# A change to a kernel

A Trainium2 kernel in Tile for eight cores. Each change is traced through the code before it is run; then its result is given, and at the end why.

## The inputs

From the reference program:

~~~python
kernel_name = 'mk_macaron_d1_jaxref_r8_884b83'
~~~

The reference program's inputs, by name, type and shape, before any split over the cores:

~~~text
L0_attn_hidden_states: bfloat16 [8, 512, 128]
L0_attn_Wq: bfloat16 [128, 128]
L0_attn_bq: bfloat16 [128]
L0_attn_Wk: bfloat16 [128, 128]
L0_attn_bk: bfloat16 [128]
L0_attn_Wv: bfloat16 [128, 128]
L0_attn_bv: bfloat16 [128]
L0_attn_Wo: bfloat16 [128, 128]
L0_attn_bo: bfloat16 [128]
L0_attn_memory_keys: bfloat16 [1, 4096, 128]
L0_attn_memory_values: bfloat16 [1, 4096, 128]
L0_attn_memory_age: bfloat16 [1, 4096]
L0_ffn_gate_w: bfloat16 [8, 128]
L0_ffn_expert_bias: bfloat16 [8]
L0_ffn_w_up: bfloat16 [8, 176, 128]
L0_ffn_w_down: bfloat16 [8, 128, 176]
L0_ffn_shared_w_up: bfloat16 [176, 128]
L0_ffn_shared_w_down: bfloat16 [128, 176]
~~~

## The kernel

This version passes the check below.

~~~python
import concourse.tile as tile
from concourse import bass, mybir
from concourse.masks import make_identity
F32 = mybir.dt.float32
BF = mybir.dt.bfloat16
ACTF = mybir.ActivationFunctionType
ALU = mybir.AluOpType
AX = mybir.AxisListType
P = 128
NT = 4
D = 128
NU = 14
MC = 32
SCALE = 128.0 ** -0.5
def input_shard_spec():
    return {"L0_attn_hidden_states": (("core_a", "core_b", "hbm"), None, None)}
def kernel(tc, ins, outs):
    nc = tc.nc
    out = outs[0]
    groups = [(0, 2), (2, 2)]
    x_in = ins["L0_attn_hidden_states"]
    with (
        tc.sbuf_pool(name="const", bufs=1) as cst,
        tc.sbuf_pool(name="work", bufs=2) as wk,
        tc.psum_pool(name="ps", bufs=1) as ps,
    ):
        xt = cst.tile([P, NT, D], BF, name="xt")
        nc.sync.dma_start(out=xt[:], in_=x_in[0].rearrange("(p t) d -> p t d", p=P))
        wuA = cst.tile([P, 8, D], BF, name="wuA")
        nc.scalar.dma_start(out=wuA[:], in_=ins["L0_ffn_w_up"][:, 0:128, :].rearrange("e h d -> h e d"))
        gw = cst.tile([8, D], BF, name="gw")
        nc.sync.dma_start(out=gw[:], in_=ins["L0_ffn_gate_w"][:, :])
        wsu = cst.tile([88, 2, D], BF, name="wsu")
        nc.sync.dma_start(out=wsu[:], in_=ins["L0_ffn_shared_w_up"].rearrange("(p c) d -> p c d", c=2))
        wuB = cst.tile([P, 4, D], BF, name="wuB")
        nc.gpsimd.memset(wuB[:], 0.0)
        wu2 = ins["L0_ffn_w_up"][:, 128:176, :].rearrange("(k a) h d -> a h k d", a=2)
        for a in range(2):
            nc.scalar.dma_start(out=wuB[64 * a:64 * a + 48, :, :], in_=wu2[a])
        wd = cst.tile([P, 8, 176], BF, name="wd")
        nc.sync.dma_start(out=wd[:], in_=ins["L0_ffn_w_down"].rearrange("e d h -> d e h"))
        wsd = cst.tile([P, 176], BF, name="wsd")
        nc.scalar.dma_start(out=wsd[:], in_=ins["L0_ffn_shared_w_down"][:, :])
        eb = cst.tile([P, 8], BF, name="eb")
        nc.scalar.dma_start(out=eb[:], in_=ins["L0_ffn_expert_bias"][:].unsqueeze(0).to_broadcast([P, 8]))
        kk = cst.tile([P, MC, D], BF, name="kk")
        nc.sync.dma_start(out=kk[:], in_=ins["L0_attn_memory_keys"][0].rearrange("(p c) d -> p c d", c=MC))
        wq = cst.tile([P, D], BF, name="wq")
        bq = cst.tile([P, 1], BF, name="bq")
        wo = cst.tile([P, D], BF, name="wo")
        bo = cst.tile([P, D], BF, name="bo")
        vv = cst.tile([P, MC, 130], BF, name="vv")
        nc.sync.dma_start(out=vv[:, :, 0:128], in_=ins["L0_attn_memory_values"][0].rearrange("(p c) d -> p c d", c=MC))
        ident = cst.tile([P, P], BF, name="ident")
        make_identity(nc, ident[:])
        nc.gpsimd.dma_start(out=wq[:], in_=ins["L0_attn_Wq"][:, :])
        nc.gpsimd.dma_start(out=wo[:], in_=ins["L0_attn_Wo"][:, :])
        nc.gpsimd.dma_start(out=bq[:], in_=ins["L0_attn_bq"][:].unsqueeze(1))
        nc.gpsimd.dma_start(out=bo[:], in_=ins["L0_attn_bo"][:].unsqueeze(0).to_broadcast([P, D]))
        junk = cst.tile([P, 512], BF, name="junk")
        mhalf = cst.tile([P, NT], F32, name="mhalf")
        avgm = cst.tile([P, P], BF, name="avgm")
        cen = cst.tile([P, P], BF, name="cen")
        ones = cst.tile([P, P], BF, name="ones")
        selk = cst.tile([64, 9], BF, name="selk")
        sel = cst.tile([64, 9, P], BF, name="sel")
        gT = cst.tile([P, 8], BF, name="gT")
        S8 = cst.tile([P, 8], F32, name="S8")
        wuT = cst.tile([P, NU, P], BF, name="wuT")
        wdT = cst.tile([P, NU, D], BF, name="wdT")
        wdB = cst.tile([P, 4, 2, 64], BF, name="wdB")
        wqT = cst.tile([P, D], BF, name="wqT")
        woT = cst.tile([P, D], BF, name="woT")
        kT = cst.tile([P, MC, P], BF, name="kT")
        shift = cst.tile([P, 1], F32, name="shift")
        RX1 = cst.tile([P, NT, 2, 32], BF, name="RX1")
        RX2 = {}
        for i in range(len(groups)):
            RX2[i] = cst.tile([P, groups[i][1], 2, 32], BF, name=f"RX2_{i}")
        V, A, G = nc.vector, nc.scalar, nc.gpsimd
        def mm(o, l, r, start=True, stop=True):
            nc.tensor.matmul(out=o, lhsT=l, rhs=r, start=start, stop=stop, skip_group_check=True)
        def tpose(o, i, n=P):
            nc.tensor.transpose(o, i, ident[0:n, 0:n])
        def psum(name, shape, dt, tag):
            return ps.tile(shape, dt, name=name, tag=tag, bufs=2 if tag in ("sc", "up") else 1)
        qT = {}
        x1, x1b, x2, o3 = {}, {}, {}, {}
        def ln_stats(src, n, nm):
            st = wk.tile([P, n, 6], F32, name="st" + nm, tag="st")
            mv = wk.tile([P, n, 2], F32, name="mv" + nm, tag="mv")
            rs = wk.tile([P, n, 1], F32, name="rs" + nm, tag="rs")
            for t in range(n):
                V.bn_stats(st[:, t, :], src[:, t, :])
            for t in range(n):
                V.bn_aggr(mv[:, t, :], st[:, t, :])
            V.tensor_scalar(out=rs[:], in0=mv[:, :, 1:2], scalar1=1e-5, scalar2=None, op0=ALU.add)
            G.tensor_tensor(out=rs[:], in0=rs[:], in1=mhalf[:, 0:n].unsqueeze(2), op=ALU.pow)
            return mv, rs
        def ln_T(src, n, nm, tag):
            mv, rs = ln_stats(src, n, nm)
            yield
            xn = wk.tile([P, n, D], BF, name="xn" + nm, tag="xn")
            for t in range(n):
                V.tensor_scalar(out=xn[:, t, :], in0=src[:, t, :], scalar1=mv[:, t, 0:1], scalar2=rs[:, t, :],
                                op0=ALU.subtract, op1=ALU.mult)
            yield
            pt = psum("xp" + nm, [P, n, P], BF, tag)
            for t in range(n):
                tpose(pt[:, t, :], xn[:, t, :])
            xT = wk.tile([P, n * P], BF, name="xT" + nm, tag="xT")
            V.tensor_copy(xT[:].rearrange("p (t k) -> p t k", t=n), pt[:])
            yield xT
        def pre(i):
            n = groups[i][1]
            N = n * P
            nm = f"a{i}"
            xT = None
            for xT in ln_T(x1[i], n, nm, "dn"):
                yield
            qp = psum("qp" + nm, [P, N], F32, "dn")
            mm(qp[:], wqT[:], xT[:])
            qT[i] = wk.tile([P, N], BF, name="qT" + nm, tag="qT")
            V.tensor_scalar(out=qT[i][:], in0=qp[:], scalar1=bq[:, 0:1], scalar2=None, op0=ALU.add)
            yield
        def make_shift(i):
            sp = psum("smp", [P, 512], F32, "sc")
            mm(sp[:], qT[i][:, 0:P], kT[:, 0:4, :].rearrange("p a b -> p (a b)"))
            mx = wk.tile([P, 1], BF, name="mx", tag="mx")
            V.reduce_max(mx[:], sp[:], axis=AX.X)
            mp = psum("mp", [P, 1], F32, "dn")
            mm(mp[:], avgm[:], mx[:])
            V.tensor_copy(shift[:], mp[:])
        def att(i):
            n = groups[i][1]
            N = n * P
            nm = f"a{i}"
            per = 1024 // N
            S = MC // per
            av = None
            prs = {}
            for s in range(S + 2):
                if s < S:
                    sc = psum("sc" + nm, [P, per, N], F32, "sc")
                    for j in range(per):
                        mm(sc[:, j, :], kT[:, s * per + j, :], qT[i][:])
                    prs[s] = wk.tile([P, per, N], BF, name="pr" + nm, tag="pr", bufs=4)
                    A.activation(out=prs[s][:], in_=sc[:], func=ACTF.Exp, bias=shift[:, 0:1], scale=SCALE)
                if s >= 2:
                    if av is None:
                        av = psum("av" + nm, [P, n, 129], F32, "av")
                    for j in range(per):
                        c = (s - 2) * per + j
                        for t in range(n):
                            mm(av[:, t, :], prs[s - 2][:, j, t * P:(t + 1) * P], vv[:, c, 0:129], start=(c == 0 and t == 0), stop=(c == MC - 1))
                yield
            rc = wk.tile([P, n, 1], F32, name="rc" + nm, tag="rc")
            V.reciprocal(rc[:], av[:, :, 128:129])
            mo = wk.tile([P, n, D], BF, name="mo" + nm, tag="mo")
            V.tensor_tensor(out=mo[:], in0=av[:, :, 0:128], in1=rc[:].to_broadcast([P, n, D]), op=ALU.mult)
            yield
            mp2 = psum("mT" + nm, [P, n, P], BF, "av")
            for t in range(n):
                tpose(mp2[:, t, :], mo[:, t, :])
            moT = wk.tile([P, n, P], BF, name="moT" + nm, tag="moT")
            V.tensor_copy(moT[:], mp2[:])
            yield
            op = psum("op" + nm, [P, n, D], F32, "av")
            for t in range(n):
                mm(op[:, t, :], moT[:, t, :], woT[:])
            x2[i] = cst.tile([P, n, D], F32, name=f"x2_{i}")
            V.tensor_tensor(out=x2[i][:], in0=op[:], in1=x1b[i][:], op=ALU.add)
            yield
        def gate2(i, act):
            n = groups[i][1]
            N = n * P
            nm = f"g{i}"
            xT = None
            for xT in ln_T(x2[i], n, nm, "up"):
                yield None
            lg = psum("lg" + nm, [P, n, 8], F32, "up")
            for t in range(n):
                mm(lg[:, t, :], xT[:, t * P:(t + 1) * P], gT[:])
            th = wk.tile([P, n, 8], F32, name="th" + nm, tag="th")
            A.activation(out=th[:], in_=lg[:], func=ACTF.Tanh, scale=0.5)
            yield None
            sg = wk.tile([P, n, 8], F32, name="sg" + nm, tag="sg")
            V.tensor_scalar(out=sg[:], in0=th[:], scalar1=0.5, scalar2=0.5, op0=ALU.mult, op1=ALU.add)
            bi = wk.tile([P, n, 8], F32, name="bi" + nm, tag="bi")
            V.tensor_tensor(out=bi[:], in0=sg[:], in1=eb[:].unsqueeze(1).to_broadcast([P, n, 8]), op=ALU.add)
            m8 = wk.tile([P, n, 8], F32, name="m8" + nm, tag="m8")
            for t in range(n):
                V.max(out=m8[:, t, :], in_=bi[:, t, :])
            for t in range(n):
                V.scalar_tensor_tensor(out=RX2[i][:, t, :, 0:8], in0=bi[:, t, :].unsqueeze(1).to_broadcast([P, 2, 8]),
                                       scalar=m8[:, t, 1:2], in1=sg[:, t, :].unsqueeze(1).to_broadcast([P, 2, 8]),
                                       op0=ALU.is_ge, op1=ALU.mult)
            yield None
            gp = psum("gp" + nm, [64, N], BF, "up")
            for t in range(n):
                tpose(gp[:, t * P:(t + 1) * P], RX2[i][:, t, :, :].rearrange("p a b -> p (a b)"))
            gr = wk.tile([64, N], BF, name="gr" + nm, tag="gr")
            V.tensor_copy(gr[:], gp[:])
            yield (xT[:], xT[:], gr[:])
        def ffn(nm, n, xs, xc, gr, utag, act_relu, pool_sq, fin):
            N = n * P
            U = 512 // N
            xg = wk.tile([P, 8, N], BF, name="xg" + nm, tag="xg")
            h = wk.tile([P, NU, N], BF, name="h" + nm, tag="h")
            dn = None
            todo, sqs = [], []
            cnt = [0]
            nd = [0]
            def bcast(o, e):
                r0 = 32 * (e % 2)
                mm(o, sel[r0:r0 + 32, e, :], gr[r0:r0 + 32, :])
            def evac(u, lo, m, rows):
                r = wk.tile([P, m, N], BF, name="r" + nm, tag="r", bufs=4)
                k = cnt[0]
                cnt[0] += 1
                on_act = k in act_relu
                if on_act:
                    A.activation(out=r[0:rows], in_=u[0:rows], func=ACTF.Relu)
                else:
                    V.tensor_scalar(out=r[0:rows], in0=u[0:rows], scalar1=0.0, scalar2=None, op0=ALU.max)
                def sq():
                    (G if k in pool_sq else V).tensor_tensor(out=h[0:rows, lo:lo + m, :], in0=r[0:rows], in1=r[0:rows], op=ALU.mult)
                if on_act or k in pool_sq:
                    sqs.append(sq)
                else:
                    sq()
                todo.append((lo, m, rows))
            def flush_sq():
                while sqs:
                    sqs.pop(0)()
            def downs(keep):
                nonlocal dn
                while len(todo) > keep:
                    lo, m, rows = todo.pop(0)
                    if dn is None:
                        dn = psum("dn" + nm, [P, n, D], F32, "dn")
                    for c in range(lo, lo + m):
                        for t in range(n):
                            mm(dn[:, t, :], h[0:rows, c, t * P:(t + 1) * P], wdT[0:rows, c, :], start=(nd[0] == 0), stop=(nd[0] == NU * n - 1))
                            nd[0] += 1
            if xs is None:
                xst = wk.tile([P, N], BF, name="xs" + nm, tag="xs")
                b = psum("bs" + nm, [P, N], F32, "up")
                bcast(b[:], 8)
                V.tensor_tensor(out=xst[:], in0=b[:], in1=xc, op=ALU.mult)
                xs = xst[:]
            Q = 8 // (2 * U)
            def scale(q):
                E0 = 2 * U * q
                xq = xg[:, E0:E0 + 2 * U, :].rearrange("p (j i) n -> p i j n", i=2)
                bt = [psum(f"b{k}" + nm, [P, U, N], F32, "up") for k in range(2)]
                for j in range(U):
                    for k in range(2):
                        bcast(bt[k][:, j, :], E0 + 2 * j + k)
                for k in range(2):
                    V.tensor_tensor(out=xq[:, k], in0=bt[k][:], in1=xc.unsqueeze(1).to_broadcast([P, U, N]), op=ALU.mult)
            scale(0)
            us = psum("us" + nm, [P, 2, N], F32, utag)
            for c in range(2):
                mm(us[0:88, c, :], wuT[:, 12 + c, 0:88], xs)
            evac(us, 12, 2, 88)
            yield
            for q in range(Q):
                E0 = 2 * U * q
                for c in range(E0, E0 + 2 * U, U):
                    u = psum("u" + nm, [P, U, N], F32, utag)
                    for k in range(U):
                        mm(u[:, k, :], wuT[:, c + k, :], xg[:, c + k, :])
                    flush_sq()
                    evac(u, c, U, P)
                    downs(2)
                    yield
                if q + 1 < Q:
                    scale(q + 1)
                u = psum("v" + nm, [P, U, N], F32, utag)
                for k in range(U):
                    m = E0 // 2 + k
                    for a in range(2):
                        mm(u[64 * a:64 * a + 64, k, :], wuT[:, 8 + m, 64 * a:64 * a + 64], xg[:, 2 * m + a, :])
                flush_sq()
                evac(u, 8 + E0 // 2, U, P)
                downs(2)
                yield
            flush_sq()
            while todo:
                downs(len(todo) - 1)
                if todo:
                    yield
            fin(dn)
            yield
        def fin1(i):
            t0, n = groups[i]
            def f(dn):
                x1[i] = cst.tile([P, n, D], F32, name=f"x1_{i}")
                V.scalar_tensor_tensor(out=x1[i][:], in0=dn[:], scalar=0.5, in1=xt[:, t0:t0 + n, :], op0=ALU.mult, op1=ALU.add)
                x1b[i] = cst.tile([P, n, D], F32, name=f"x1b_{i}")
                G.tensor_tensor(out=x1b[i][:], in0=x1[i][:], in1=bo[:].unsqueeze(1).to_broadcast([P, n, D]), op=ALU.add)
            return f
        def fin2(i):
            n = groups[i][1]
            def f(dn):
                o3[i] = cst.tile([P, n, D], BF, name=f"o3_{i}")
                V.scalar_tensor_tensor(out=o3[i][:], in0=dn[:], scalar=0.5, in1=x2[i][:], op0=ALU.mult, op1=ALU.add)
            return f
        def run(*gens):
            live = [list(g) if isinstance(g, tuple) else [g, 1] for g in gens]
            while live:
                for g in list(live):
                    for _ in range(g[1]):
                        try:
                            next(g[0])
                        except StopIteration:
                            live.remove(g)
                            break
        def step(g, k=1):
            for _ in range(k):
                try:
                    next(g)
                except StopIteration:
                    return
        ET = mybir.EngineType
        with tc.manual_schedule(engines={ET.PE, ET.Activation, ET.DVE, ET.Pool}):
            V.memset(junk[:], 1.0)
            V.memset(mhalf[:], -0.5)
            V.memset(avgm[:], -SCALE / P)
            V.memset(ones[:], 1.0)
            V.memset(RX1[:], 0.0)
            G.memset(wdB[:], 0.0)
            for i in RX2:
                G.memset(RX2[i][:], 0.0)
            G.memset(vv[:, :, 128:130], 1.0)
            V.tensor_tensor(out=selk[:], in0=ident[0:64, 0:9], in1=ident[0:64, 9:18], op=ALU.add)
            V.tensor_scalar(out=cen[:], in0=ident[:], scalar1=-1.0 / P, scalar2=None, op0=ALU.add)
            V.tensor_tensor(out=selk[:], in0=selk[:], in1=ident[0:64, 32:41], op=ALU.add)
            V.tensor_tensor(out=selk[:], in0=selk[:], in1=ident[0:64, 41:50], op=ALU.add)
            A.copy(sel[:], selk[:].unsqueeze(2).to_broadcast([64, 9, P]))
            wm = psum("wm", [P, 512], F32, "dn")
            for k in range(4):
                mm(wm[:], junk[:, 0:P], junk[:])
            xp = psum("xp", [P, NT, P], BF, "up")
            for t in range(NT):
                tpose(xp[:, t, :], xt[:, t, :])
            mv, rs = None, None
            st = wk.tile([P, NT, 6], F32, name="st1", tag="st1")
            mv = wk.tile([P, NT, 2], F32, name="mv1", tag="mv1")
            rg = wk.tile([P, NT, 9], F32, name="rg1", tag="rg1")
            for t in range(NT):
                V.bn_stats(st[:, t, :], xt[:, t, :])
            for t in range(NT):
                V.bn_aggr(mv[:, t, :], st[:, t, :])
            V.tensor_scalar(out=rg[:, :, 8:9], in0=mv[:, :, 1:2], scalar1=1e-5, scalar2=None, op0=ALU.add)
            G.tensor_tensor(out=rg[:, :, 8:9], in0=rg[:, :, 8:9], in1=mhalf[:].unsqueeze(2), op=ALU.pow)
            xT1 = cst.tile([P, NT * P], BF, name="xT1")
            V.tensor_copy(xT1[:].rearrange("p (t k) -> p t k", t=NT), xp[:])
            t0 = psum("ptg", [P, 512], BF, "up")
            tpose(t0[:, 0:8], gw[:], 8)
            V.tensor_copy(gT[:], t0[:, 0:8])
            xcp = psum("xcp", [P, NT * P], F32, "av")
            mm(xcp[:], cen[:], xT1[:])
            xc1 = cst.tile([P, NT * P], F32, name="xc1")
            A.copy(xc1[:], xcp[:])
            t1 = psum("pts", [P, 8], F32, "up")
            mm(t1[:], ones[:], gT[:])
            V.tensor_copy(S8[:], t1[:])
            lg = psum("lg1", [P, NT, 8], F32, "up")
            for t in range(NT):
                mm(lg[:, t, :], xT1[:, t * P:(t + 1) * P], gT[:])
            nl = wk.tile([P, NT, 8], F32, name="nl1", tag="nl1")
            V.tensor_tensor(out=nl[:], in0=S8[:].unsqueeze(1).to_broadcast([P, NT, 8]), in1=mv[:, :, 0:1].to_broadcast([P, NT, 8]), op=ALU.mult)
            V.tensor_tensor(out=nl[:], in0=lg[:], in1=nl[:], op=ALU.subtract)
            rsb = rg[:, :, 8:9].to_broadcast([P, NT, 8])
            pu = psum("pu", [P, 16, P], BF, "sc")
            for c in range(8):
                tpose(pu[:, c, :], wuA[:, c, :])
            for c in range(2):
                tpose(pu[:, 12 + c, 0:88], wsu[:, c, :], 88)
            for c in range(4):
                tpose(pu[:, 8 + c, :], wuB[:, c, :])
            V.tensor_tensor(out=nl[:], in0=nl[:], in1=rsb, op=ALU.mult)
            th = wk.tile([P, NT, 8], F32, name="th1", tag="th1")
            A.activation(out=th[:], in_=nl[:], func=ACTF.Tanh, scale=0.5)
            A.copy(wuT[:, 0:8, :], pu[:, 0:8, :])
            sg = wk.tile([P, NT, 8], F32, name="sg1", tag="sg1")
            V.tensor_scalar(out=sg[:], in0=th[:], scalar1=0.5, scalar2=0.5, op0=ALU.mult, op1=ALU.add)
            bi = wk.tile([P, NT, 8], F32, name="bi1", tag="bi1")
            V.tensor_tensor(out=bi[:], in0=sg[:], in1=eb[:].unsqueeze(1).to_broadcast([P, NT, 8]), op=ALU.add)
            V.tensor_tensor(out=sg[:], in0=sg[:], in1=rsb, op=ALU.mult)
            m8 = wk.tile([P, NT, 8], F32, name="m81", tag="m81")
            for t in range(NT):
                V.max(out=m8[:, t, :], in_=bi[:, t, :])
            V.tensor_tensor(out=bi[:], in0=bi[:], in1=m8[:, :, 1:2].to_broadcast([P, NT, 8]), op=ALU.is_ge)
            V.tensor_tensor(out=rg[:, :, 0:8], in0=bi[:], in1=sg[:], op=ALU.mult)
            rb = rg[:].unsqueeze(2).to_broadcast([P, NT, 2, 9])
            V.tensor_copy(RX1[:, :, :, 0:9], rb)
            V.tensor_tensor(out=RX1[:, :, :, 9:18], in0=rb, in1=RX1[:, :, :, 0:9], op=ALU.subtract)
            gp = psum("gp1", [64, NT * P], BF, "up")
            for t in range(NT):
                tpose(gp[:, t * P:(t + 1) * P], RX1[:, t, :, :].rearrange("p a b -> p (a b)"))
            gr1 = cst.tile([64, NT * P], BF, name="gr1")
            V.tensor_copy(gr1[:], gp[:])
            V.tensor_copy(wuT[:, 12:14, 0:88], pu[:, 12:14, 0:88])
            V.tensor_copy(wuT[:, 8:12, :], pu[:, 8:12, :])
            G.tensor_copy(wdB[:, :, :, 0:48], wd[:, :, 128:176].rearrange("d (k a) h -> d k a h", a=2))
            def prep_down():
                pd = psum("pd", [P, 16, P], BF, "sc")
                wsdf = wsd[:].rearrange("d (p c) -> d c p", c=2)
                for c in range(8):
                    tpose(pd[:, c, :], wd[:, c, 0:128])
                A.copy(wdT[:, 0:8, :], pd[:, 0:8, :])
                for c in range(2):
                    tpose(pd[0:88, 12 + c, :], wsdf[:, c, :])
                for c in range(4):
                    tpose(pd[:, 8 + c, :], wdB[:, c, :, :].rearrange("d a h -> d (a h)"))
                V.tensor_copy(wdT[0:88, 12:14, :], pd[0:88, 12:14, :])
                V.tensor_copy(wdT[:, 8:12, :], pd[:, 8:12, :])
            def prep_k():
                tq = psum("ptq", [P, 2, P], BF, "av")
                tpose(tq[:, 0, :], wq[:])
                tpose(tq[:, 1, :], wo[:])
                A.copy(wqT[:], tq[:, 0, :])
                A.copy(woT[:], tq[:, 1, :])
                for hh in range(2):
                    pk = psum("pk", [P, 16, P], BF, "sc")
                    for k in range(2):
                        for c in range(8):
                            tpose(pk[:, 8 * k + c, :], kk[:, hh * 16 + 8 * k + c, :])
                        o = kT[:, hh * 16 + 8 * k:hh * 16 + 8 * k + 8, :]
                        if k == 0:
                            V.tensor_copy(o, pk[:, 0:8, :])
                        else:
                            A.copy(o, pk[:, 8:16, :])
                        yield
            def f1(i, utag, act_relu, pool_sq):
                t0, n = groups[i]
                cs = slice(t0 * P, (t0 + n) * P)
                return ffn(f"f{i}", n, None, xc1[:, cs], gr1[:, cs], utag, act_relu, pool_sq, fin1(i))
            ALL = set(range(20))
            g0 = f1(0, "up", ALL, {1, 4})
            step(g0, 1)
            prep_down()
            run(g0, (prep_k(), 1))
            p0 = pre(0)
            f1b = f1(1, "up", {0, 1, 2}, {1, 4})
            run(p0, (f1b, 1)) if False else None
            step(p0, 1)
            step(f1b, 1)
            step(p0, 1)
            step(f1b, 1)
            step(p0, 2)
            make_shift(0)
            step(f1b, 1)
            a0 = att(0)
            step(a0, 1)
            for k in range(5):
                step(a0, 1)
                step(f1b, 2)
            step(f1b, 20)
            p1 = pre(1)
            for k in range(4):
                step(a0, 1)
                step(p1, 1)
            a1 = att(1)
            step(a1, 2)
            step(a0, 20)
            z0 = None
            gg = gate2(0, None)
            for k in range(20):
                try:
                    z0 = next(gg) or z0
                except StopIteration:
                    break
                if k % 2:
                    step(a1, 1)
            f2a = ffn("g0", groups[0][1], z0[0], z0[1], z0[2], "up", {0}, {1, 4}, fin2(0))
            for k in range(4):
                step(a1, 1)
                step(f2a, 2)
            step(a1, 20)
            gg = gate2(1, None)
            z1 = None
            for k in range(20):
                try:
                    z1 = next(gg) or z1
                except StopIteration:
                    break
                step(f2a, 1)
            step(f2a, 30)
            f2b = ffn("g1", groups[1][1], z1[0], z1[1], z1[2], "sc", ALL, {1, 4}, fin2(1))
            step(f2b, 40)
        ev = [cst.tile([P, 8, n, D], BF, name=f"ev{i}") for i, (t0, n) in enumerate(groups)]
        with tc.collective(replica_groups=[list(range(8))], shared_outs=[e[:] for e in ev], sems=len(groups)) as cc:
            for i in range(len(groups)):
                cc.remote_dma_broadcast_einops(ev[i][:].rearrange("p r t d -> p r (t d)"), o3[i][:].rearrange("p t d -> p (t d)"),
                                               remote_sem=cc.sems[i], repeat="R p f -> S p R f")
            for i in range(len(groups)):
                cc.wait_inc(cc.sems[i], 16, acquire=[ev[i][:]])
        of = out.rearrange("r (p t) d -> p r t d", p=P)
        for i, (t0, n) in enumerate(groups):
            nc.sync.dma_start(out=of[:, :, t0:t0 + n, :], in_=ev[i][:])
~~~

## The check

Each version is built for the chip and then run in the instruction-level simulator with its race detector on. The run must end, and the outputs must be finite and agree with the reference within bounds. A version can fail by a data race, a semaphore race, a deadlock, NaN or inf, wrong values, a read of memory that it has not written, or a refusal by the build. The simulator fills memory that was never written with NaN and refuses most reads of bytes that still belong to an earlier tile. Tile gives a tile its slot at its first write; tiles of one tag take their slots in the order in which the code first writes them, while other ready work may be reordered; a deadlock over slots is found when the kernel is built. The race detector takes semaphore waits and drains, with what follows from them, as order. Queue order serves between TensorE's matmuls and transposes, except in the row-tile case below; on another engine it does not order a compute instruction's write after an earlier compute instruction's read, whatever the distance. It also counts as data races, when nothing orders them, two engines on one PSUM bank and 32-partition quadrant, reads included; two matmuls from different row tiles of one tiling mode into one bank and quadrant; and two Pool instructions in which different Q7 cores both read or both write the same 16 partitions, the cores being counted from each operand's start partition. A wait on an engine's compute instruction covers its earlier compute instructions. Most reads of SBUF or PSUM bytes last written under another tensor's name are refused, padding included.

## Change 1, to the kernel above

~~~diff
--- before.py
+++ after.py
@@ -17,7 +17,7 @@
 def kernel(tc, ins, outs):
     nc = tc.nc
     out = outs[0]
-    groups = [(0, 2), (2, 2)]
+    groups = [(0, 1), (1, 1), (2, 1), (3, 1)]
     x_in = ins["L0_attn_hidden_states"]
     with (
         tc.sbuf_pool(name="const", bufs=1) as cst,
@@ -30,22 +30,23 @@
         nc.scalar.dma_start(out=wuA[:], in_=ins["L0_ffn_w_up"][:, 0:128, :].rearrange("e h d -> h e d"))
         gw = cst.tile([8, D], BF, name="gw")
         nc.sync.dma_start(out=gw[:], in_=ins["L0_ffn_gate_w"][:, :])
+        eb = cst.tile([P, 8], BF, name="eb")
+        nc.sync.dma_start(out=eb[:], in_=ins["L0_ffn_expert_bias"][:].unsqueeze(0).to_broadcast([P, 8]))
         wsu = cst.tile([88, 2, D], BF, name="wsu")
         nc.sync.dma_start(out=wsu[:], in_=ins["L0_ffn_shared_w_up"].rearrange("(p c) d -> p c d", c=2))
         wuB = cst.tile([P, 4, D], BF, name="wuB")
-        nc.gpsimd.memset(wuB[:], 0.0)
+        nc.vector.memset(wuB[:], 0.0)
         wu2 = ins["L0_ffn_w_up"][:, 128:176, :].rearrange("(k a) h d -> a h k d", a=2)
         for a in range(2):
-            nc.scalar.dma_start(out=wuB[64 * a:64 * a + 48, :, :], in_=wu2[a])
+            nc.sync.dma_start(out=wuB[64 * a:64 * a + 48, :, :], in_=wu2[a])
+        wsd = cst.tile([P, 176], BF, name="wsd")
+        nc.sync.dma_start(out=wsd[:], in_=ins["L0_ffn_shared_w_down"][:, :])
         wd = cst.tile([P, 8, 176], BF, name="wd")
         nc.sync.dma_start(out=wd[:], in_=ins["L0_ffn_w_down"].rearrange("e d h -> d e h"))
-        wsd = cst.tile([P, 176], BF, name="wsd")
-        nc.scalar.dma_start(out=wsd[:], in_=ins["L0_ffn_shared_w_down"][:, :])
-        eb = cst.tile([P, 8], BF, name="eb")
-        nc.scalar.dma_start(out=eb[:], in_=ins["L0_ffn_expert_bias"][:].unsqueeze(0).to_broadcast([P, 8]))
+        wq = cst.tile([P, D], BF, name="wq")
+        nc.sync.dma_start(out=wq[:], in_=ins["L0_attn_Wq"][:, :])
         kk = cst.tile([P, MC, D], BF, name="kk")
         nc.sync.dma_start(out=kk[:], in_=ins["L0_attn_memory_keys"][0].rearrange("(p c) d -> p c d", c=MC))
-        wq = cst.tile([P, D], BF, name="wq")
         bq = cst.tile([P, 1], BF, name="bq")
         wo = cst.tile([P, D], BF, name="wo")
         bo = cst.tile([P, D], BF, name="bo")
@@ -53,7 +54,7 @@
         nc.sync.dma_start(out=vv[:, :, 0:128], in_=ins["L0_attn_memory_values"][0].rearrange("(p c) d -> p c d", c=MC))
         ident = cst.tile([P, P], BF, name="ident")
         make_identity(nc, ident[:])
-        nc.gpsimd.dma_start(out=wq[:], in_=ins["L0_attn_Wq"][:, :])
+        tiny = cst.tile([P, 8], F32, name="tiny")
         nc.gpsimd.dma_start(out=wo[:], in_=ins["L0_attn_Wo"][:, :])
         nc.gpsimd.dma_start(out=bq[:], in_=ins["L0_attn_bq"][:].unsqueeze(1))
         nc.gpsimd.dma_start(out=bo[:], in_=ins["L0_attn_bo"][:].unsqueeze(0).to_broadcast([P, D]))
@@ -116,19 +117,22 @@
             N = n * P
             nm = f"a{i}"
             xT = None
-            for xT in ln_T(x1[i], n, nm, "dn"):
-                yield
-            qp = psum("qp" + nm, [P, N], F32, "dn")
+            for xT in ln_T(x1[i], n, nm, "up"):
+                yield
+            qp = psum("qp" + nm, [P, N], F32, "up")
             mm(qp[:], wqT[:], xT[:])
             qT[i] = wk.tile([P, N], BF, name="qT" + nm, tag="qT")
             V.tensor_scalar(out=qT[i][:], in0=qp[:], scalar1=bq[:, 0:1], scalar2=None, op0=ALU.add)
             yield
+            if i == 0:
+                make_shift(i)
+                yield
         def make_shift(i):
-            sp = psum("smp", [P, 512], F32, "sc")
-            mm(sp[:], qT[i][:, 0:P], kT[:, 0:4, :].rearrange("p a b -> p (a b)"))
+            sp = psum("smp", [P, 256], F32, "up")
+            mm(sp[:], qT[i][:, 0:P], kT[:, 0:2, :].rearrange("p a b -> p (a b)"))
             mx = wk.tile([P, 1], BF, name="mx", tag="mx")
             V.reduce_max(mx[:], sp[:], axis=AX.X)
-            mp = psum("mp", [P, 1], F32, "dn")
+            mp = psum("mp", [P, 1], F32, "up")
             mm(mp[:], avgm[:], mx[:])
             V.tensor_copy(shift[:], mp[:])
         def att(i):
@@ -259,7 +263,9 @@
                         bcast(bt[k][:, j, :], E0 + 2 * j + k)
                 for k in range(2):
                     V.tensor_tensor(out=xq[:, k], in0=bt[k][:], in1=xc.unsqueeze(1).to_broadcast([P, U, N]), op=ALU.mult)
+            yield
             scale(0)
+            yield
             us = psum("us" + nm, [P, 2, N], F32, utag)
             for c in range(2):
                 mm(us[0:88, c, :], wuT[:, 12 + c, 0:88], xs)
@@ -325,66 +331,70 @@
                     return
         ET = mybir.EngineType
         with tc.manual_schedule(engines={ET.PE, ET.Activation, ET.DVE, ET.Pool}):
+            V.memset(tiny[:], 0.0)
+            A.activation(out=tiny[:], in_=tiny[:], func=ACTF.Tanh)
             V.memset(junk[:], 1.0)
             V.memset(mhalf[:], -0.5)
-            V.memset(avgm[:], -SCALE / P)
             V.memset(ones[:], 1.0)
             V.memset(RX1[:], 0.0)
-            G.memset(wdB[:], 0.0)
-            for i in RX2:
-                G.memset(RX2[i][:], 0.0)
-            G.memset(vv[:, :, 128:130], 1.0)
+            V.memset(wdB[:], 0.0)
+            V.memset(avgm[:], -SCALE / P)
             V.tensor_tensor(out=selk[:], in0=ident[0:64, 0:9], in1=ident[0:64, 9:18], op=ALU.add)
             V.tensor_scalar(out=cen[:], in0=ident[:], scalar1=-1.0 / P, scalar2=None, op0=ALU.add)
             V.tensor_tensor(out=selk[:], in0=selk[:], in1=ident[0:64, 32:41], op=ALU.add)
             V.tensor_tensor(out=selk[:], in0=selk[:], in1=ident[0:64, 41:50], op=ALU.add)
-            A.copy(sel[:], selk[:].unsqueeze(2).to_broadcast([64, 9, P]))
             wm = psum("wm", [P, 512], F32, "dn")
-            for k in range(4):
-                mm(wm[:], junk[:, 0:P], junk[:])
+            def warm(k, w=512):
+                for _ in range(k):
+                    mm(wm[:, 0:w], junk[:, 0:P], junk[:, 0:w])
+            warm(4)
             xp = psum("xp", [P, NT, P], BF, "up")
             for t in range(NT):
                 tpose(xp[:, t, :], xt[:, t, :])
-            mv, rs = None, None
             st = wk.tile([P, NT, 6], F32, name="st1", tag="st1")
             mv = wk.tile([P, NT, 2], F32, name="mv1", tag="mv1")
             rg = wk.tile([P, NT, 9], F32, name="rg1", tag="rg1")
+            xT1 = cst.tile([P, NT * P], BF, name="xT1")
+            A.copy(xT1[:].rearrange("p (t k) -> p t k", t=NT), xp[:])
             for t in range(NT):
                 V.bn_stats(st[:, t, :], xt[:, t, :])
             for t in range(NT):
                 V.bn_aggr(mv[:, t, :], st[:, t, :])
             V.tensor_scalar(out=rg[:, :, 8:9], in0=mv[:, :, 1:2], scalar1=1e-5, scalar2=None, op0=ALU.add)
             G.tensor_tensor(out=rg[:, :, 8:9], in0=rg[:, :, 8:9], in1=mhalf[:].unsqueeze(2), op=ALU.pow)
-            xT1 = cst.tile([P, NT * P], BF, name="xT1")
-            V.tensor_copy(xT1[:].rearrange("p (t k) -> p t k", t=NT), xp[:])
+            for i in RX2:
+                G.memset(RX2[i][:], 0.0)
+            G.memset(vv[:, :, 128:130], 1.0)
             t0 = psum("ptg", [P, 512], BF, "up")
             tpose(t0[:, 0:8], gw[:], 8)
             V.tensor_copy(gT[:], t0[:, 0:8])
+            t1 = psum("pts", [P, 8], F32, "up")
+            mm(t1[:], ones[:], gT[:])
+            V.tensor_copy(S8[:], t1[:])
+            nl = wk.tile([P, NT, 8], F32, name="nl1", tag="nl1")
+            V.tensor_tensor(out=nl[:], in0=S8[:].unsqueeze(1).to_broadcast([P, NT, 8]), in1=mv[:, :, 0:1].to_broadcast([P, NT, 8]), op=ALU.mult)
+            lg = psum("lg1", [P, NT, 8], F32, "up")
+            for t in range(NT):
+                mm(lg[:, t, :], xT1[:, t * P:(t + 1) * P], gT[:])
             xcp = psum("xcp", [P, NT * P], F32, "av")
             mm(xcp[:], cen[:], xT1[:])
             xc1 = cst.tile([P, NT * P], F32, name="xc1")
             A.copy(xc1[:], xcp[:])
-            t1 = psum("pts", [P, 8], F32, "up")
-            mm(t1[:], ones[:], gT[:])
-            V.tensor_copy(S8[:], t1[:])
-            lg = psum("lg1", [P, NT, 8], F32, "up")
-            for t in range(NT):
-                mm(lg[:, t, :], xT1[:, t * P:(t + 1) * P], gT[:])
-            nl = wk.tile([P, NT, 8], F32, name="nl1", tag="nl1")
-            V.tensor_tensor(out=nl[:], in0=S8[:].unsqueeze(1).to_broadcast([P, NT, 8]), in1=mv[:, :, 0:1].to_broadcast([P, NT, 8]), op=ALU.mult)
             V.tensor_tensor(out=nl[:], in0=lg[:], in1=nl[:], op=ALU.subtract)
             rsb = rg[:, :, 8:9].to_broadcast([P, NT, 8])
             pu = psum("pu", [P, 16, P], BF, "sc")
             for c in range(8):
                 tpose(pu[:, c, :], wuA[:, c, :])
+            V.tensor_tensor(out=nl[:], in0=nl[:], in1=rsb, op=ALU.mult)
+            th = wk.tile([P, NT, 8], F32, name="th1", tag="th1")
+            A.activation(out=th[:], in_=nl[:], func=ACTF.Tanh, scale=0.5)
+            A.copy(sel[:], selk[:].unsqueeze(2).to_broadcast([64, 9, P]))
+            A.copy(wuT[:, 0:8, :], pu[:, 0:8, :])
             for c in range(2):
                 tpose(pu[:, 12 + c, 0:88], wsu[:, c, :], 88)
             for c in range(4):
                 tpose(pu[:, 8 + c, :], wuB[:, c, :])
-            V.tensor_tensor(out=nl[:], in0=nl[:], in1=rsb, op=ALU.mult)
-            th = wk.tile([P, NT, 8], F32, name="th1", tag="th1")
-            A.activation(out=th[:], in_=nl[:], func=ACTF.Tanh, scale=0.5)
-            A.copy(wuT[:, 0:8, :], pu[:, 0:8, :])
+            warm(3)
             sg = wk.tile([P, NT, 8], F32, name="sg1", tag="sg1")
             V.tensor_scalar(out=sg[:], in0=th[:], scalar1=0.5, scalar2=0.5, op0=ALU.mult, op1=ALU.add)
             bi = wk.tile([P, NT, 8], F32, name="bi1", tag="bi1")
@@ -398,107 +408,106 @@
             rb = rg[:].unsqueeze(2).to_broadcast([P, NT, 2, 9])
             V.tensor_copy(RX1[:, :, :, 0:9], rb)
             V.tensor_tensor(out=RX1[:, :, :, 9:18], in0=rb, in1=RX1[:, :, :, 0:9], op=ALU.subtract)
+            V.tensor_copy(wuT[:, 12:14, 0:88], pu[:, 12:14, 0:88])
             gp = psum("gp1", [64, NT * P], BF, "up")
+            gr1 = cst.tile([64, NT * P], BF, name="gr1")
             for t in range(NT):
                 tpose(gp[:, t * P:(t + 1) * P], RX1[:, t, :, :].rearrange("p a b -> p (a b)"))
-            gr1 = cst.tile([64, NT * P], BF, name="gr1")
-            V.tensor_copy(gr1[:], gp[:])
-            V.tensor_copy(wuT[:, 12:14, 0:88], pu[:, 12:14, 0:88])
-            V.tensor_copy(wuT[:, 8:12, :], pu[:, 8:12, :])
-            G.tensor_copy(wdB[:, :, :, 0:48], wd[:, :, 128:176].rearrange("d (k a) h -> d k a h", a=2))
+            V.tensor_copy(gr1[:, 0:P], gp[:, 0:P])
             def prep_down():
-                pd = psum("pd", [P, 16, P], BF, "sc")
-                wsdf = wsd[:].rearrange("d (p c) -> d c p", c=2)
+                V.tensor_copy(wuT[:, 8:12, :], pu[:, 8:12, :])
+                pd = psum("pd", [P, 8, P], BF, "av")
                 for c in range(8):
                     tpose(pd[:, c, :], wd[:, c, 0:128])
-                A.copy(wdT[:, 0:8, :], pd[:, 0:8, :])
+                A.copy(wdT[:, 0:8, :], pd[:])
+                yield
+                V.tensor_copy(gr1[:, P:], gp[:, P:])
+                V.tensor_copy(wdB[:, :, :, 0:48], wd[:, :, 128:176].rearrange("d (k a) h -> d k a h", a=2))
+                wsdf = wsd[:].rearrange("d (p c) -> d c p", c=2)
+                pd = psum("pd", [P, 8, P], BF, "av")
                 for c in range(2):
-                    tpose(pd[0:88, 12 + c, :], wsdf[:, c, :])
+                    tpose(pd[0:88, c, :], wsdf[:, c, :])
                 for c in range(4):
-                    tpose(pd[:, 8 + c, :], wdB[:, c, :, :].rearrange("d a h -> d (a h)"))
-                V.tensor_copy(wdT[0:88, 12:14, :], pd[0:88, 12:14, :])
-                V.tensor_copy(wdT[:, 8:12, :], pd[:, 8:12, :])
+                    tpose(pd[:, 4 + c, :], wdB[:, c, :, :].rearrange("d a h -> d (a h)"))
+                V.tensor_copy(wdT[0:88, 12:14, :], pd[0:88, 0:2, :])
+                V.tensor_copy(wdT[:, 8:12, :], pd[:, 4:8, :])
+                yield
             def prep_k():
                 tq = psum("ptq", [P, 2, P], BF, "av")
                 tpose(tq[:, 0, :], wq[:])
                 tpose(tq[:, 1, :], wo[:])
-                A.copy(wqT[:], tq[:, 0, :])
-                A.copy(woT[:], tq[:, 1, :])
-                for hh in range(2):
-                    pk = psum("pk", [P, 16, P], BF, "sc")
-                    for k in range(2):
-                        for c in range(8):
-                            tpose(pk[:, 8 * k + c, :], kk[:, hh * 16 + 8 * k + c, :])
-                        o = kT[:, hh * 16 + 8 * k:hh * 16 + 8 * k + 8, :]
-                        if k == 0:
-                            V.tensor_copy(o, pk[:, 0:8, :])
-                        else:
-                            A.copy(o, pk[:, 8:16, :])
-                        yield
+                V.tensor_copy(wqT[:], tq[:, 0, :])
+                V.tensor_copy(woT[:], tq[:, 1, :])
+                yield
+                for k in range(4):
+                    pk = psum("pk", [P, 8, P], BF, "av")
+                    for c in range(8):
+                        tpose(pk[:, c, :], kk[:, 8 * k + c, :])
+                    o = kT[:, 8 * k:8 * k + 8, :]
+                    if k % 2 == 0:
+                        V.tensor_copy(o, pk[:])
+                    else:
+                        A.copy(o, pk[:])
+                    yield
             def f1(i, utag, act_relu, pool_sq):
                 t0, n = groups[i]
                 cs = slice(t0 * P, (t0 + n) * P)
-                return ffn(f"f{i}", n, None, xc1[:, cs], gr1[:, cs], utag, act_relu, pool_sq, fin1(i))
+                yield from ffn(f"f{i}", n, None, xc1[:, cs], gr1[:, cs], utag, act_relu, pool_sq, fin1(i))
+            z = {}
+            def gt(i):
+                for r in gate2(i, None):
+                    if r is not None:
+                        z[i] = r
+                    yield
+            def f2(i, utag, act_relu, pool_sq):
+                yield from ffn(f"g{i}", groups[i][1], z[i][0], z[i][1], z[i][2], utag, act_relu, pool_sq, fin2(i))
             ALL = set(range(20))
-            g0 = f1(0, "up", ALL, {1, 4})
-            step(g0, 1)
-            prep_down()
-            run(g0, (prep_k(), 1))
-            p0 = pre(0)
-            f1b = f1(1, "up", {0, 1, 2}, {1, 4})
-            run(p0, (f1b, 1)) if False else None
-            step(p0, 1)
-            step(f1b, 1)
-            step(p0, 1)
-            step(f1b, 1)
-            step(p0, 2)
-            make_shift(0)
-            step(f1b, 1)
-            a0 = att(0)
-            step(a0, 1)
-            for k in range(5):
-                step(a0, 1)
-                step(f1b, 2)
-            step(f1b, 20)
-            p1 = pre(1)
-            for k in range(4):
-                step(a0, 1)
-                step(p1, 1)
-            a1 = att(1)
-            step(a1, 2)
-            step(a0, 20)
-            z0 = None
-            gg = gate2(0, None)
-            for k in range(20):
+            ev = []
+            def plan(gen, start, dt, need=None):
+                ev.append((start, dt, gen, need))
+            PQ = {1}
+            plan(f1(0, "sc", ALL, PQ), 8.0, 0.5)
+            plan(prep_down(), 8.6, 0.9)
+            plan(prep_k(), 10.8, 0.8)
+            plan(pre(0), 12.5, 0.8, (x1, 0))
+            plan(f1(1, "up", ALL, PQ), 12.6, 0.5)
+            plan(att(0), 17.0, 1.2, (qT, 0))
+            plan(pre(1), 17.1, 0.9, (x1, 1))
+            plan(f1(2, "up", ALL, PQ), 17.2, 0.6)
+            plan(att(1), 23.0, 1.2, (qT, 1))
+            plan(pre(2), 22.5, 0.9, (x1, 2))
+            plan(f1(3, "up", ALL, PQ), 22.6, 0.5)
+            plan(gt(0), 26.5, 0.6, (x2, 0))
+            plan(att(2), 29.0, 1.2, (qT, 2))
+            plan(pre(3), 28.5, 0.9, (x1, 3))
+            plan(f2(0, "up", ALL, PQ), 30.1, 0.5, (z, 0))
+            plan(gt(1), 32.5, 0.6, (x2, 1))
+            plan(att(3), 35.0, 1.2, (qT, 3))
+            plan(f2(1, "up", ALL, PQ), 36.0, 0.5, (z, 1))
+            plan(gt(2), 38.5, 0.6, (x2, 2))
+            plan(f2(2, "up", ALL, PQ), 42.3, 0.5, (z, 2))
+            plan(gt(3), 46.0, 0.3, (x2, 3))
+            plan(f2(3, "sc", ALL, PQ), 48.3, 0.5, (z, 3))
+            import heapq
+            hq = [(t0, k, dt, gen, need) for k, (t0, dt, gen, need) in enumerate(ev)]
+            heapq.heapify(hq)
+            while hq:
+                t0, k, dt, gen, need = heapq.heappop(hq)
+                if need is not None and need[1] not in need[0]:
+                    heapq.heappush(hq, (t0 + 0.25, k, dt, gen, need))
+                    continue
                 try:
-                    z0 = next(gg) or z0
+                    next(gen)
                 except StopIteration:
-                    break
-                if k % 2:
-                    step(a1, 1)
-            f2a = ffn("g0", groups[0][1], z0[0], z0[1], z0[2], "up", {0}, {1, 4}, fin2(0))
-            for k in range(4):
-                step(a1, 1)
-                step(f2a, 2)
-            step(a1, 20)
-            gg = gate2(1, None)
-            z1 = None
-            for k in range(20):
-                try:
-                    z1 = next(gg) or z1
-                except StopIteration:
-                    break
-                step(f2a, 1)
-            step(f2a, 30)
-            f2b = ffn("g1", groups[1][1], z1[0], z1[1], z1[2], "sc", ALL, {1, 4}, fin2(1))
-            step(f2b, 40)
-        ev = [cst.tile([P, 8, n, D], BF, name=f"ev{i}") for i, (t0, n) in enumerate(groups)]
-        with tc.collective(replica_groups=[list(range(8))], shared_outs=[e[:] for e in ev], sems=len(groups)) as cc:
+                    continue
+                heapq.heappush(hq, (t0 + dt, k, dt, gen, need))
+        evt = [cst.tile([P, 8, n, D], BF, name=f"ev{i}") for i, (t0, n) in enumerate(groups)]
+        with tc.collective(replica_groups=[list(range(8))], shared_outs=[e[:] for e in evt], sems=len(groups)) as cc:
             for i in range(len(groups)):
-                cc.remote_dma_broadcast_einops(ev[i][:].rearrange("p r t d -> p r (t d)"), o3[i][:].rearrange("p t d -> p (t d)"),
+                cc.remote_dma_broadcast_einops(evt[i][:].rearrange("p r t d -> p r (t d)"), o3[i][:].rearrange("p t d -> p (t d)"),
                                                remote_sem=cc.sems[i], repeat="R p f -> S p R f")
             for i in range(len(groups)):
-                cc.wait_inc(cc.sems[i], 16, acquire=[ev[i][:]])
+                cc.wait_inc(cc.sems[i], 16, acquire=[evt[i][:]])
         of = out.rearrange("r (p t) d -> p r t d", p=P)
         for i, (t0, n) in enumerate(groups):
-            nc.sync.dma_start(out=of[:, :, t0:t0 + n, :], in_=ev[i][:])
+            nc.sync.dma_start(out=of[:, :, t0:t0 + n, :], in_=evt[i][:])
~~~

### Trace

1. Hunks in diff order.
 - `groups` becomes four groups of n=1, so N=128 and `per`=8, S=4, U=4, Q=1.
 - Loads: `eb`, `wuB`, `wsd` and `wq` move to the sync queue. The `wuB` memset moves to Vector, and `tiny` is new.
 - `pre`/`make_shift`: the PSUM tag goes from "dn" and "sc" to "up"; `smp` shrinks to [P,256]; the shift is called inside `pre(0)`.
 - `ffn`: two new yields surround `scale(0)`.
 - Setup: the `wdB` memset moves to Vector, `tiny` goes through Tanh, `warm` is added, and `sel` is copied later.
 - `gr1` is evacuated in two parts. The second part, and the `wuT[:, 8:12]` copy, move into `prep_down`.
 - `prep_down`/`prep_k`: `pd`, `tq` and `pk` use tag "av", as [P,8,P] tiles.
 - The hand interleaving becomes a heap of (time, generator), and `ev` is renamed `evt` for the outputs.

2. PSUM space. "sc" is [P,8,128] F32 = 4096 B, two banks, times 2 slots = 4 banks. `pu` is also 4096 B. "up" is at most 2048 B, times 2 = 2 banks. "dn" is 1 bank. "av" holds `xcp` at 2048 B and `pd` at 8·128·2 = 2048 B, so 1 bank. The total is 8 banks, and each matmul output stays in one bank. Space closes.

3. New operands. `V.memset(wuB[:], 0.0)` precedes the two loads over its rows, and rows 48..63 and 112..127 stay zero. `tiny` is written before its Tanh. `V.memset(wdB[:], 0.0)` precedes `V.tensor_copy(wdB[:, :, :, 0:48], ...)`, whose source `wd` is in SBUF. `RX2` and the `vv` ones columns are still set by Pool before use. The moves raise no legality or unwritten-read question.

4. Does `smp` read `kT[:, 0:2, :]` after it is written? `prep_k` is planned at 10.8 with dt 0.8: `tq` at 10.8, and the first `pk` with its copy to `kT[:, 0:8, :]` at 11.6. `pre(0)` starts at 12.5 and reaches `make_shift` on its fifth step, 15.7. Written first; closed.

5. `f1(0)` by hand, from 8.0 with dt 0.5.
 - 8.0: `bs` in "up", and `xst`.
 - 8.5: `scale(0)`.
 - 9.0: `us` in "sc".
 - 9.5 and 10.0: the two `u` tiles.
 - 10.5: `v`.
 - 11.0: downs.
 - 11.5: last downs and `fin`, which sets `x1[0]`.
 - `prep_down` runs at 8.6 and 9.5. At 9.5 the tie goes to k=0, so `f1(0)` is issued first.

6. "sc" at the start: `pu` holds one slot, and `us` takes the other at 9.0. `u` at 9.5 needs one of the two freed. The last reader of `pu` is `V.tensor_copy(wuT[:, 8:12, :], pu[:, 8:12, :])`, issued at 8.6, before `us` is evacuated. Closed.

7. "up" at the start. Before the heap, `gp1` is written by four transposes, and only `V.tensor_copy(gr1[:, 0:P], gp[:, 0:P])` follows. Its remaining reader is `V.tensor_copy(gr1[:, P:], gp[:, P:])`, which stands after the first yield of `prep_down`, at 9.5. The slot of `gp1` is therefore busy until that copy.
 - At 8.0 `bs` takes the other of the two slots and is freed by the multiply into `xst`.
 - At 8.5 `bt = [psum(f"b{k}" + nm, [P, U, N], F32, "up") for k in range(2)]` asks for two slots at once. `b0` takes the slot of `bs`; `b1` needs the slot of `gp1`.
 - The transposes of `gp1` are done, but its second copy has not been issued.

8. Can the second copy run ahead? The section is `with tc.manual_schedule(engines={ET.PE, ET.Activation, ET.DVE, ET.Pool})`, whose name and engine set say that these engines keep the written order; its implementation is not printed. In that order Vector meets `V.tensor_tensor(out=xq[:, k], in0=bt[k][:], ...)` for k=0 and k=1 at 8.5, before the `gr1[:, P:]` copy of 9.5.
 - The k=0 multiply reads `b0`, whose j=1 broadcast stands behind the j=0 write of `b1` on TensorE.
 - That write of `b1` waits for the slot of `gp1`, and the slot waits for a Vector copy behind both multiplies.
 - The Trainium skill's PSUM page has the VectorE queue as strict FIFO, so the emitted order cannot be overtaken on the chip. This closes a cycle between PE and DVE: a deadlock over "up" slots, found at build.

9. "av" during attention, tested separately, one slot. `pre(0)` writes `qT[0]` at 14.9, before 17.0, so `att(0)` runs on time with dt 1.2: s=0..5 at 17.0, 18.2, 19.4, 20.6, 21.8 and 23.0, then `rc`/`mo` at 24.2, `mT` at 25.4 and `op` at 26.6.
 - `f1(1)` from 12.6 sets `x1[1]` at 16.1. `pre(1)` from 17.1 sets `qT[1]` at 19.8.
 - `att(1)` runs s=0 at 23.0, s=1 at 24.2 and s=2 at 25.4, where it first writes its `av`. It keeps that tile until its `mo` at 30.2.
 - `op` of `att(0)` at 26.6 needs the same single slot. On PE it stands ahead of the s=3..5 matmuls of `att(1)`, which must finish before `mo` can release the slot.
 - Whichever side wins the tie at 25.4, this is a second cycle of the same kind. The starts 29.0 and 35.0 repeat the pattern.

10. Earlier users of "av": `xcp` is copied out by Activation before `pd`; each `pd`, `tq` and `pk` is filled and emptied within one heap step, the last `pk` at 14.0, before 19.4. No cycle there.

11. "dn": `wm` is written by `warm(4)` and `warm(3)` and never read, so it is released before the `dn` of `f1(0)`, opened at 10.0 and read at 11.5. `f1(1)` opens its own near 14.6. `pre` no longer uses "dn". Closed for these.

12. The tail: `o3` is filled for all four groups, `evt` has four tiles, `sems=len(groups)` is 4, and each wait asks for 16 as before. Nothing in it runs before the build's slot check.

13. Weighing: two independent slot cycles exist under the written engine order, the `gp1`/`b1` one first and the `av` one later. A build that let Vector and TensorE work move ahead inside the manual section would dissolve both, and that is the only printed doubt. No race, NaN or wrong index was found ahead of them. The forecast is a deadlock reported when the kernel is built, at the `scale(0)` of `f1(0)`.

Verdict before the run: it deadlocks (chance of passing: 10 in 100).

### Result

The version deadlocked.

~~~text
concourse.bass_interp.DeadlockException: Deadlock detected!
Tile b1f0_274 (needed by I-276, InstMatmult from kernel.py::83) is waiting for a slot of tag 'up' of pool 'ps' (bufs=2); all of that tag's slots are held by b0f0_273, gp1_260.
If the tiles on a line above must be live at the same time, raise bufs= for their tag or give some of them another tag.
Core 0, ins I-277, InstMatmult from kernel.py::83 deadlocked waiting for instruction I-276, InstMatmult from kernel.py::83 to start in instruction I-277
Core 0, ins I-278, InstMatmult from kernel.py::83 deadlocked waiting for instruction I-277, InstMatmult from kernel.py::83 to start in instruction I-278
~~~

## Trying a fix

Steps 7 and 8 hold: `b1f0_274` waits on `up` while `b0f0_273` and `gp1_260` hold both slots. The second `gp` copy is moved ahead of `scale(0)`. Step 9's cycle over `av` is mended too, with `mT` and `op` moved to `up`, where each is emptied at once.

~~~diff
--- before.py
+++ after.py
@@ -164,5 +164,5 @@
             V.tensor_tensor(out=mo[:], in0=av[:, :, 0:128], in1=rc[:].to_broadcast([P, n, D]), op=ALU.mult)
             yield
-            mp2 = psum("mT" + nm, [P, n, P], BF, "av")
+            mp2 = psum("mT" + nm, [P, n, P], BF, "up")
             for t in range(n):
                 tpose(mp2[:, t, :], mo[:, t, :])
@@ -170,5 +170,5 @@
             V.tensor_copy(moT[:], mp2[:])
             yield
-            op = psum("op" + nm, [P, n, D], F32, "av")
+            op = psum("op" + nm, [P, n, D], F32, "up")
             for t in range(n):
                 mm(op[:, t, :], moT[:, t, :], woT[:])
@@ -415,4 +415,5 @@
                 tpose(gp[:, t * P:(t + 1) * P], RX1[:, t, :, :].rearrange("p a b -> p (a b)"))
             V.tensor_copy(gr1[:, 0:P], gp[:, 0:P])
+            V.tensor_copy(gr1[:, P:], gp[:, P:])
             def prep_down():
                 V.tensor_copy(wuT[:, 8:12, :], pu[:, 8:12, :])
@@ -422,5 +423,4 @@
                 A.copy(wdT[:, 0:8, :], pd[:])
                 yield
-                V.tensor_copy(gr1[:, P:], gp[:, P:])
                 V.tensor_copy(wdB[:, :, :, 0:48], wd[:, :, 128:176].rearrange("d (k a) h -> d k a h", a=2))
                 wsdf = wsd[:].rearrange("d (p c) -> d c p", c=2)
~~~

`gp1` is now drained before the heap starts. Each `av` accumulator closes before the next opens: 24.2 before 25.4, 30.2 before 31.4, 36.2 before 37.4. Every `up` tile of the heap is filled and drained within one step, and PSUM stays at 8 banks. The `dn` tiles never overlap, and `qT`, `xT` and `pr` are read before their slots return. What remains is a hidden race or a wrong value in parts not yet run. Chance of passing: 86 in 100.

The patched version passed the check.

The build and the simulated run pass, though the patched version was not run on a chip. The patch cures the slot fault that the build reported: the last read of `gp1` now stands ahead of the writes that need its slot. It gives up deferring the second part of `gr1` past the start of `f1(0)`. The need of the `mT` and `op` hunks is unproven. Starting `att(1)` and its successors later would be another place to mend `av`.

## Why change 1 failed

The deciding rule, from the message: a tile cannot start while all slots of its tag are held, and the instructions behind it in a kept engine order wait in turn. If each read that would free a slot waits for one of them, or stands behind one that does in its engine's kept order, the cycle is closed. In the kernel before the change `gp1` was also on "up", but one full `V.tensor_copy(gr1[:], gp[:])` freed it before `ffn` began.

On a chip. The build stops while the instructions are being ordered, so no program exists and nothing reaches a chip.

The trace in hindsight. Steps 7 and 8 decided it and hold. Step 1 is wrong on `tq`: it stays a [P, 2, P] tile and was already on "av"; nothing later turns on it.

Step 8 took the order kept by `manual_schedule` from its name and engine set, its implementation not being printed; the message's chain from I-276 to I-277 and I-278 bears it out for TensorE.

Step 9 named a second cycle, on "av" between `att(0)` and `att(1)`. Its times recount correctly (19.4, 25.4, 26.6, 30.2), but the build stopped earlier, so no run showed it. The patched version does not have it. Before the change `step(a1, 2)` kept `att(1)` short of its `av` until `step(a0, 20)` had finished `att(0)`.

To carry over. When a change moves the last read of a tile later in a written engine order, as splitting a PSUM evacuation across a yield does here, count the tiles of its tag that are live at once before that read, and check that the tag's `bufs` covers them together with the held tile.
